# Release signals for the gather and one-hot buffers in the four edge passes

A Trainium2 kernel in raw Bass, reviewed for correctness before it was run.

## The reference

~~~python
import numpy as np
import jax
import jax.numpy as jnp
def _softmax(x, axis=-1):
    return jax.nn.softmax(x, axis=axis)
def _gelu(x):
    return jax.nn.gelu(x, approximate=True)
def _silu(x):
    return jax.nn.silu(x)
def _sigmoid(x):
    return jax.nn.sigmoid(x)
def _layernorm(x, axis=-1, eps=1e-05):
    m = jnp.mean(x, axis=axis, keepdims=True)
    v = jnp.var(x, axis=axis, keepdims=True)
    return (x - m) / jnp.sqrt(v + eps)
def _scatter_add(tgt, idx, src, axis=0):
    return tgt.at[idx].add(src)
def _segment_sum(src, seg, n):
    return jax.ops.segment_sum(src, seg, n)
kernel_name = 'mk_gnn_resnorm_d4_gnn_r8_40c523'
def setup_inputs(seed: int=0):
    np.random.seed(seed)
    _w = jnp.asarray
    def _rec_inputs():
        import jax
        import jax.numpy as jnp
        _gk = jax.random.key(seed)
        x = -0.0001006 + 1 * jax.random.normal(jax.random.fold_in(_gk, 1), (6250, 96), jnp.float32)
        _s = jax.random.randint(jax.random.fold_in(_gk, 2), (50000,), 0, 6250, jnp.int32)
        _d = jax.random.randint(jax.random.fold_in(_gk, 3), (50000,), 0, 6250, jnp.int32)
        _loop = jnp.arange(6250, dtype=jnp.int32)
        src = jnp.concatenate([_s, _d, _loop])
        dst = jnp.concatenate([_d, _s, _loop])
        _o = jnp.argsort(dst, stable=True)
        src = src[_o]
        dst = dst[_o]
        edge_attr_96 = 5.93493e-05 + 1.00006 * jax.random.normal(jax.random.fold_in(_gk, 12), (106250, 96), jnp.float32)
        edge_weight = jax.random.uniform(jax.random.fold_in(_gk, 14), (106250,), jnp.float32, 0.0, 0.999998)
        return (x, src, dst, edge_attr_96, edge_weight)
    x, src, dst, edge_attr_96, edge_weight = _rec_inputs()
    def _L0_gnn_setup():
        import jax, jax.numpy as jnp
        import numpy as np
        N_NODES = 6250
        N_EDGES = 100000
        IN_DIM = 96
        NUM_HEADS = 8
        HEAD_DIM = IN_DIM // NUM_HEADS
        key = jax.random.key(seed)
        ks = jax.random.split(key, 11)
        s = 1.0 / np.sqrt(IN_DIM)
        return {'x': jax.random.normal(ks[0], (N_NODES, IN_DIM), dtype=jnp.float32), 'edge_index': jax.random.randint(ks[1], (2, N_EDGES), 0, N_NODES, dtype=jnp.int64), 'edge_attr': jax.random.normal(ks[2], (N_EDGES, IN_DIM), dtype=jnp.float32), 'Wq': jax.random.normal(ks[3], (IN_DIM, IN_DIM), dtype=jnp.float32) * s, 'bq': jax.random.normal(ks[4], (IN_DIM,), dtype=jnp.float32) * s, 'Wk': jax.random.normal(ks[5], (IN_DIM, IN_DIM), dtype=jnp.float32) * s, 'bk': jax.random.normal(ks[6], (IN_DIM,), dtype=jnp.float32) * s, 'We': jax.random.normal(ks[7], (IN_DIM, IN_DIM), dtype=jnp.float32) * s, 'be': jax.random.normal(ks[8], (IN_DIM,), dtype=jnp.float32) * s, 'Wv': jax.random.normal(ks[9], (IN_DIM, IN_DIM), dtype=jnp.float32) * s, 'bv': jax.random.normal(ks[10], (IN_DIM,), dtype=jnp.float32) * s}
    _L0_gnn_all = _L0_gnn_setup()
    _L0_gnn_in = {k: v for k, v in _L0_gnn_all.items() if k in ('Wq', 'bq', 'Wk', 'bk', 'We', 'be', 'Wv', 'bv')}
    del _L0_gnn_all
    def _L1_gnn_setup():
        import jax, jax.numpy as jnp
        import numpy as np
        N_NODES = 12500
        N_EDGES = 100000
        D = 96
        BN_EPS = 1e-05
        LEAKY_SLOPE = 0.01
        def _batch_norm(h, gamma, beta):
            mu = h.mean(axis=0)
            var = jnp.mean(jnp.square(h - mu), axis=0)
            return gamma * (h - mu) * jax.lax.rsqrt(var + BN_EPS) + beta
        def _forward(x, edge_index, W_self1, W_neigh1, W_pool, b_pool, W_self2, W_neigh2, g1, beta1, g2, beta2):
            src, dst = (edge_index[0], edge_index[1])
            n = x.shape[0]
            deg = jax.ops.segment_sum(jnp.ones((src.shape[0],), x.dtype), dst, num_segments=n)
            agg_sum = jax.ops.segment_sum(x[src], dst, num_segments=n)
            h_mean = agg_sum / jnp.maximum(deg, 1.0)[:, None]
            out1 = x @ W_self1 + h_mean @ W_neigh1
            out1 = _batch_norm(out1, g1, beta1)
            hp = jax.nn.relu(x @ W_pool + b_pool)
            agg_max = jax.ops.segment_max(hp[src], dst, num_segments=n)
            h_max = jnp.where(deg[:, None] > 0, agg_max, 0.0)
            out2 = x @ W_self2 + h_max @ W_neigh2
            out2 = _batch_norm(out2, g2, beta2)
            return jax.nn.leaky_relu(out1 + out2, negative_slope=LEAKY_SLOPE)
        key = jax.random.key(seed)
        ks = jax.random.split(key, 9)
        x = jax.random.normal(ks[0], (N_NODES, D), dtype=jnp.float32)
        edge_index = jax.random.randint(ks[1], (2, N_EDGES), 0, N_NODES, dtype=jnp.int64)
        s = 0.05
        return {'x': x, 'edge_index': edge_index, 'W_self1': jax.random.normal(ks[2], (D, D), dtype=jnp.float32) * s, 'W_neigh1': jax.random.normal(ks[3], (D, D), dtype=jnp.float32) * s, 'W_pool': jax.random.normal(ks[4], (D, D), dtype=jnp.float32) * s, 'b_pool': jax.random.normal(ks[5], (D,), dtype=jnp.float32) * s, 'W_self2': jax.random.normal(ks[6], (D, D), dtype=jnp.float32) * s, 'W_neigh2': jax.random.normal(ks[7], (D, D), dtype=jnp.float32) * s, 'g1': jnp.ones((D,), jnp.float32), 'beta1': jnp.zeros((D,), jnp.float32), 'g2': jnp.ones((D,), jnp.float32), 'beta2': jnp.zeros((D,), jnp.float32)}
    _L1_gnn_all = _L1_gnn_setup()
    _L1_gnn_in = {k: v for k, v in _L1_gnn_all.items() if k in ('W_self1', 'W_neigh1', 'W_pool', 'b_pool', 'W_self2', 'W_neigh2', 'g1', 'beta1', 'g2', 'beta2')}
    del _L1_gnn_all
    def _L2_gnn_setup():
        import jax, jax.numpy as jnp
        import numpy as np
        N_NODES = 6250
        N_EDGES = 100000
        D_IN = 96
        D_OUT = 96
        key = jax.random.key(seed)
        k1, k2, k3, k4 = jax.random.split(key, 4)
        feat = jax.random.normal(k1, (N_NODES, D_IN), dtype=jnp.float32)
        std = (2.0 / (D_IN + D_OUT)) ** 0.5
        weight = jax.random.normal(k2, (D_IN, D_OUT), dtype=jnp.float32) * std
        bias = jnp.zeros((D_OUT,), dtype=jnp.float32)
        src = jax.random.randint(k3, (N_EDGES,), 0, N_NODES, dtype=jnp.int64)
        dst = jax.random.randint(k4, (N_EDGES,), 0, N_NODES, dtype=jnp.int64)
        return {'feat': feat, 'weight': weight, 'bias': bias, 'src': src, 'dst': dst}
    _L2_gnn_all = _L2_gnn_setup()
    _L2_gnn_in = {k: v for k, v in _L2_gnn_all.items() if k in ('weight', 'bias')}
    del _L2_gnn_all
    def _L3_gnn_setup():
        import jax, jax.numpy as jnp
        import numpy as np
        LN_EPS = 1e-05
        N_NODES = 6250
        N_EDGES = 100000
        IN_DIM = 96
        OUT_DIM = 96
        key = jax.random.key(seed)
        k = jax.random.split(key, 5)
        x = jax.random.normal(k[0], (N_NODES, IN_DIM), dtype=jnp.float32)
        edge_index = jax.random.randint(k[1], (2, N_EDGES), 0, N_NODES, dtype=jnp.int64 if jax.config.read('jax_enable_x64') else jnp.int32)
        edge_weight = jax.random.uniform(k[2], (N_EDGES,), dtype=jnp.float32)
        W = jax.random.normal(k[3], (IN_DIM, OUT_DIM), dtype=jnp.float32) / np.sqrt(IN_DIM)
        bias = jnp.zeros((OUT_DIM,), dtype=jnp.float32)
        gamma = jnp.ones((OUT_DIM,), dtype=jnp.float32)
        beta = jnp.zeros((OUT_DIM,), dtype=jnp.float32)
        return {'x': x, 'edge_index': edge_index, 'edge_weight': edge_weight, 'W': W, 'bias': bias, 'gamma': gamma, 'beta': beta}
    _L3_gnn_all = _L3_gnn_setup()
    _L3_gnn_in = {k: v for k, v in _L3_gnn_all.items() if k in ('W', 'bias', 'gamma', 'beta')}
    del _L3_gnn_all
    return {'x': x, 'src': src, 'dst': dst, 'edge_attr_96': edge_attr_96, 'edge_weight': edge_weight, 'L0_gnn_Wq': _L0_gnn_in['Wq'], 'L0_gnn_bq': _L0_gnn_in['bq'], 'L0_gnn_Wk': _L0_gnn_in['Wk'], 'L0_gnn_bk': _L0_gnn_in['bk'], 'L0_gnn_We': _L0_gnn_in['We'], 'L0_gnn_be': _L0_gnn_in['be'], 'L0_gnn_Wv': _L0_gnn_in['Wv'], 'L0_gnn_bv': _L0_gnn_in['bv'], 'L1_gnn_W_self1': _L1_gnn_in['W_self1'], 'L1_gnn_W_neigh1': _L1_gnn_in['W_neigh1'], 'L1_gnn_W_pool': _L1_gnn_in['W_pool'], 'L1_gnn_b_pool': _L1_gnn_in['b_pool'], 'L1_gnn_W_self2': _L1_gnn_in['W_self2'], 'L1_gnn_W_neigh2': _L1_gnn_in['W_neigh2'], 'L1_gnn_g1': _L1_gnn_in['g1'], 'L1_gnn_beta1': _L1_gnn_in['beta1'], 'L1_gnn_g2': _L1_gnn_in['g2'], 'L1_gnn_beta2': _L1_gnn_in['beta2'], 'L2_gnn_weight': _L2_gnn_in['weight'], 'L2_gnn_bias': _L2_gnn_in['bias'], 'L3_gnn_W': _L3_gnn_in['W'], 'L3_gnn_bias': _L3_gnn_in['bias'], 'L3_gnn_gamma': _L3_gnn_in['gamma'], 'L3_gnn_beta': _L3_gnn_in['beta']}
def reference(x, src, dst, edge_attr_96, edge_weight, L0_gnn_Wq, L0_gnn_bq, L0_gnn_Wk, L0_gnn_bk, L0_gnn_We, L0_gnn_be, L0_gnn_Wv, L0_gnn_bv, L1_gnn_W_self1, L1_gnn_W_neigh1, L1_gnn_W_pool, L1_gnn_b_pool, L1_gnn_W_self2, L1_gnn_W_neigh2, L1_gnn_g1, L1_gnn_beta1, L1_gnn_g2, L1_gnn_beta2, L2_gnn_weight, L2_gnn_bias, L3_gnn_W, L3_gnn_bias, L3_gnn_gamma, L3_gnn_beta):
    import jax
    import jax.numpy as jnp
    def _L0_gnn_ref(x, edge_index, edge_attr, Wq, bq, Wk, bk, We, be, Wv, bv):
        import jax, jax.numpy as jnp
        import numpy as np
        N_NODES = 6250
        N_EDGES = 100000
        IN_DIM = 96
        NUM_HEADS = 8
        HEAD_DIM = IN_DIM // NUM_HEADS
        N = x.shape[0]
        H, D = (NUM_HEADS, HEAD_DIM)
        Q_h = (x @ Wq + bq).reshape(N, H, D)
        K_h = (x @ Wk + bk).reshape(N, H, D)
        V_h = (x @ Wv + bv).reshape(N, H, D)
        E = (edge_attr @ We + be).reshape(-1, H, D)
        src_idx = edge_index[0]
        dst_idx = edge_index[1]
        src = K_h[src_idx]
        dest = Q_h[dst_idx]
        score = src * dest / jnp.sqrt(jnp.asarray(D, x.dtype))
        score = score * E
        score = jnp.exp(jnp.clip(score.sum(-1, keepdims=True), -5.0, 5.0))
        msg = V_h[src_idx] * score
        wV = jax.ops.segment_sum(msg, dst_idx, num_segments=N)
        Z = jax.ops.segment_sum(score, dst_idx, num_segments=N)
        h_out = wV / (Z + 1e-06)
        return h_out.reshape(N, H * D)
    def _L1_gnn_ref(x, edge_index, W_self1, W_neigh1, W_pool, b_pool, W_self2, W_neigh2, g1, beta1, g2, beta2):
        import jax, jax.numpy as jnp
        import numpy as np
        N_NODES = 12500
        N_EDGES = 100000
        D = 96
        BN_EPS = 1e-05
        LEAKY_SLOPE = 0.01
        def _batch_norm(h, gamma, beta):
            mu = h.mean(axis=0)
            var = jnp.mean(jnp.square(h - mu), axis=0)
            return gamma * (h - mu) * jax.lax.rsqrt(var + BN_EPS) + beta
        def _forward(x, edge_index, W_self1, W_neigh1, W_pool, b_pool, W_self2, W_neigh2, g1, beta1, g2, beta2):
            src, dst = (edge_index[0], edge_index[1])
            n = x.shape[0]
            deg = jax.ops.segment_sum(jnp.ones((src.shape[0],), x.dtype), dst, num_segments=n)
            agg_sum = jax.ops.segment_sum(x[src], dst, num_segments=n)
            h_mean = agg_sum / jnp.maximum(deg, 1.0)[:, None]
            out1 = x @ W_self1 + h_mean @ W_neigh1
            out1 = _batch_norm(out1, g1, beta1)
            hp = jax.nn.relu(x @ W_pool + b_pool)
            agg_max = jax.ops.segment_max(hp[src], dst, num_segments=n)
            h_max = jnp.where(deg[:, None] > 0, agg_max, 0.0)
            out2 = x @ W_self2 + h_max @ W_neigh2
            out2 = _batch_norm(out2, g2, beta2)
            return jax.nn.leaky_relu(out1 + out2, negative_slope=LEAKY_SLOPE)
        return _forward(x, edge_index, W_self1, W_neigh1, W_pool, b_pool, W_self2, W_neigh2, g1, beta1, g2, beta2)
    def _L2_gnn_ref(feat, weight, bias, src, dst):
        import jax, jax.numpy as jnp
        import numpy as np
        N_NODES = 6250
        N_EDGES = 100000
        D_IN = 96
        D_OUT = 96
        N = feat.shape[0]
        ones = jnp.ones(src.shape[0], dtype=feat.dtype)
        out_deg = jax.ops.segment_sum(ones, src, num_segments=N)
        in_deg = jax.ops.segment_sum(ones, dst, num_segments=N)
        ci = jnp.clip(out_deg, 1.0, None) ** (-0.5)
        cj = jnp.clip(in_deg, 1.0, None) ** (-0.5)
        msg = feat[src] * ci[src, None]
        agg = jax.ops.segment_sum(msg, dst, num_segments=N) * cj[:, None]
        h = jnp.where(in_deg[:, None] > 0, agg, feat)
        return jnp.matmul(h, weight) + bias
    def _L3_gnn_ref(x, edge_index, edge_weight, W, bias, gamma, beta):
        import jax, jax.numpy as jnp
        import numpy as np
        LN_EPS = 1e-05
        N_NODES = 6250
        N_EDGES = 100000
        IN_DIM = 96
        OUT_DIM = 96
        h = x @ W
        src, dst = (edge_index[0], edge_index[1])
        msgs = h[src] * edge_weight[:, None]
        agg = jax.ops.segment_sum(msgs, dst, num_segments=x.shape[0])
        y = agg + bias
        mu = jnp.mean(y, axis=-1, keepdims=True)
        var = jnp.mean(jnp.square(y - mu), axis=-1, keepdims=True)
        y = (y - mu) * jax.lax.rsqrt(var + LN_EPS)
        return y * gamma + beta
    edge_index = jnp.stack([src, dst])
    x = _layernorm(x + _L0_gnn_ref(x, edge_index, edge_attr_96, L0_gnn_Wq, L0_gnn_bq, L0_gnn_Wk, L0_gnn_bk, L0_gnn_We, L0_gnn_be, L0_gnn_Wv, L0_gnn_bv), axis=-1)
    x = _layernorm(x + _L1_gnn_ref(x, edge_index, L1_gnn_W_self1, L1_gnn_W_neigh1, L1_gnn_W_pool, L1_gnn_b_pool, L1_gnn_W_self2, L1_gnn_W_neigh2, L1_gnn_g1, L1_gnn_beta1, L1_gnn_g2, L1_gnn_beta2), axis=-1)
    x = _layernorm(x + _L2_gnn_ref(x, L2_gnn_weight, L2_gnn_bias, src, dst), axis=-1)
    x = _layernorm(x + _L3_gnn_ref(x, edge_index, edge_weight, L3_gnn_W, L3_gnn_bias, L3_gnn_gamma, L3_gnn_beta), axis=-1)
    return x
_drawn_inputs = setup_inputs
def setup_inputs(seed=0):
    import zlib
    import numpy as np
    out = dict(_drawn_inputs(seed))
    spreads = {'L1_gnn_g1': (1.0, 0.2),
     'L1_gnn_beta1': (0.0, 0.1),
     'L1_gnn_g2': (1.0, 0.2),
     'L1_gnn_beta2': (0.0, 0.1),
     'L2_gnn_bias': (0.0, 0.1),
     'L3_gnn_bias': (0.0, 0.349),
     'L3_gnn_gamma': (1.0, 0.2),
     'L3_gnn_beta': (0.0, 0.1)}
    factors = {'L1_gnn_b_pool': 24.0}
    for name, (base, spread) in spreads.items():
        noise = np.random.default_rng([zlib.crc32(name.encode()), seed]).standard_normal(out[name].shape)
        drawn = base * np.exp(spread * noise) if base else spread * noise
        out[name] = jnp.asarray(drawn.astype(out[name].dtype))
    for name, factor in factors.items():
        out[name] = (out[name] * factor).astype(out[name].dtype)
    return out
~~~

## The kernel before

This version passed the check below.

Parts that the change does not touch are left out, as marked.

~~~python
from contextlib import ExitStack
import concourse.bass as bass
from concourse import mybir
P = 128
TQ = 4
QE = TQ * P
GQ = 4
GP = GQ // 2
CT = 4
CN = CT * P
HEADS = 8
RJ = 8
LN_EPS = 1e-5
BN_EPS = 1e-5
BN_DIM = 6
ALU = mybir.AluOpType
ACT = mybir.ActivationFunctionType
F32 = mybir.dt.float32
BF16 = mybir.dt.bfloat16
I32 = mybir.dt.int32
AX_X = mybir.AxisListType.X
def node_tiles(n):
# ... lines 23 to 47 left out
def gnn_kernel(nc, N, E, dims, a):
    F = dims["F"]
    NT, QT, ET = node_tiles(N), q_tiles(N), edge_tiles(E)
    NP, NPQ, EP = NT * P, QT * P, ET * P
    NQ, NG = ET // TQ, ET // TQ // GQ
    NC = -(-NT // CT)
    QC = -(-QT // CT)
    RP = ET // RJ
    D = F // HEADS
    F1 = F + 1
    KV, PAIR = 2 * F, 2 * F
    SC = F + HEADS
    AGG = SC + 1
    ACC = NP + QE
    KB = 8
# ... lines 63 to 73 left out
    TAIL = ready(0) // GQ
# ... lines 75 to 78 left out
    with ctx:
        def sb(name, shape, dt=F32):
            return ctx.enter_context(nc.sbuf_tensor(name, shape, dt))
        def sem(name):
            return ctx.enter_context(nc.semaphore(name))
        def sems(name, n):
            return [sem(f"{name}{m}") for m in range(n)]
        def dram(name, shape, dt=F32):
            return nc.dram_tensor(name, shape, dt, kind="Internal").ap()
        kv_table = dram("kv_table", (NP, KV))
        q_table = dram("q_table", (NPQ, F))
        pair_table = dram("pair_table", (NP, PAIR))
        ci_table = dram("ci_table", (NP, F))
        h_table = dram("h_table", (NP, F))
        rank_rows = dram("rank_rows", (NQ, QE), BF16)
        keep_rows = dram("keep_rows", (NQ, QE), BF16)
# ... lines 95 to 174 left out
        W = RJ * P
        prep = [spare[:, at + m * W:at + (m + 1) * W] for m in range(3)]
        assert at + 3 * W + ET + 2 * NQ <= 2 * NP
        QB = 4
# ... lines 179 to 192 left out
        bank = [ctx.enter_context(nc.psum_tensor(f"bank{n}", [P, 512], F32)) for n in range(8)]
# ... lines 194 to 221 left out
        prod_step, prod_done, score_step, clip_done, exp_done, msg_done = (
            sem(n) for n in ("prod_step", "prod_done", "score_step", "clip_done", "exp_done", "msg_done"))
        turn_done, scan_done, back_done, peak_done, last_done, sel_done, hot_done, hist_done = (
            sem(n) for n in ("turn_done", "scan_done", "back_done", "peak_done", "last_done", "sel_done", "hot_done", "hist_done"))
        max_held, max_copied = sem("max_held"), sem("max_copied")
        edge_sems = [sem(n) for n in ("same_done", "agg_done", "held", "copied")]
        class Pass:
            def __init__(self, n):
                self.n = n
                self.same_done, self.agg_done, self.held, self.copied = (Signal(x, n * NQ) for x in edge_sems)
                self.rows = n * NG * 16 * TQ
        passes = [Pass(n) for n in range(4)]
        a_turned, a_sum, a_scale, a_x, a_turned_x, a_cols, a_pool, a_relu = (
            sem(f"a_{n}") for n in ("turned", "sum", "scale", "x", "turned_x", "cols", "pool", "relu"))
        node_var, node_dev = sem("node_var"), sem("node_dev")
        a_var, c_var, d_var, e_var = (Signal(node_var, m * NC) for m in range(4))
# ... lines 238 to 242 left out
        deg_done, deg_turned, deg_copied, deg_out, deg_in_wide = (
            sem(f"deg_{n}") for n in ("done", "turned", "copied", "out", "in_wide"))
        b_mean, b_mm, b_stat = sem("b_mean"), sem("b_mm"), sem("b_stat")
        b_copy, bn_done, c_part, c_both, c_slope, c_turned = (
# ... lines 247 to 252 left out
        QUERIES = 6
        PREP = 16
        FOLD = PREP + 6
# ... lines 256 to 263 left out
        PLAIN = [(0, 1, False, True), (1, TAIL, True, True), (TAIL, NG, False, True)]
        FIRST = [(0, PREP // GQ, False, True), (PREP // GQ, TAIL, True, True), (TAIL, NG, False, True)]
        SIDE = NT // GQ
        WITH_SIDE = [(0, 1, False, True), (1, SIDE, True, True), (SIDE, SIDE + 1, False, True),
# ... lines 268 to 272 left out
        NODES = "targets are sorted node numbers, and every node has an edge"
        LATE = NQ - TAIL * GQ - 1
        COUNT = -(-LATE // GQ)
        COUNTED = [(0, COUNT, False, True), (COUNT, TAIL, True, True), (TAIL, NG, False, True)]
# ... lines 277 to 310 left out
        def store_pair(sp, c):
            n = len(tiles_of(c))
            wait(sp, a_x, c + 1)
            sp.dma_start(rows_of(pair_table, c, 0, F), x_nodes[:, c * CT:c * CT + n, :]).then_inc(x_outs[c % 2], 16)
            wait(sp, a_relu, c + 1)
            sp.dma_start(rows_of(pair_table, c, F, PAIR), half[:, c % 2, 0:n, :]).then_inc(relu_outs[c % 2], 16)
        def store_h(sp, c):
            wait(sp, d_table, c + 1)
            sp.dma_start(rows_of(h_table, c, 0, F), half[:, c % 2, 0:len(tiles_of(c)), :]).then_inc(d_outs[c % 2], 16)
        def store_out(sp, c):
            wait(sp, e_table, c + 1)
# ... lines 322 to 324 left out
        def _(sp):
# ... lines 326 to 434 left out
            for c in range(NC):
                wait(sp, c_table, c + 1)
                sp.dma_start(rows_of(ci_table, c, 0, F), half[:, c % 2, 0:len(tiles_of(c)), :]).then_inc(c_outs[c % 2], 16)
            sp.dma_start(weight_col[:], a["weight_cols"]).then_inc(s_weight, 16)
            for slot in range(NQ + 2):
                for c in ripe(slot, 2):
                    store_h(sp, c)
            for slot in range(NQ + 3):
                for c in ripe(slot, 3):
                    store_out(sp, c)
            for b in range(2):
                wait(sp, e_outs[b], 16 * len(range(b, NC, 2)))
        def edge_pass_pool(pool, table, width, freed):
            for q in range(NQ):
                k = q % GQ
                wait(pool, freed, q - GQ + 1)
                for j in range(TQ):
                    t = q * TQ + j
                    pool.indirect_dma_start(rows[:, k, j, 0:width], None, table,
                                            bass.IndirectOffsetOnAxis(ap=src_idx[:, t:t + 1], axis=0)).then_inc(rows_in[k], 16)
        @block.gpsimd
        def _(pool):
            pool.memset(ident[:], 0.0).then_inc(made, 1)
            pool.wait_ge(made, 1)
            pool.affine_select(out=ident[:], in_=ident[:], compare_op=ALU.not_equal, fill=1.0, base=0,
                               pattern=[[-1, P]], channel_multiplier=1).then_inc(made, 1)
            pool.iota(iota_s[:], [[1, P]], base=0, channel_multiplier=0, allow_small_or_imprecise_dtypes=True).then_inc(made_col, 1)
            pool.iota(iota_col[:], [[0, 1]], base=0, channel_multiplier=1, allow_small_or_imprecise_dtypes=True).then_inc(made_col, 1)
            pool.wait_ge(made_col, 2)
            for n, (tile, value) in enumerate(((x_cols[F:F1, 4 * CN:NPQ], 1.0), (msg[:, :, :, SC:AGG], 1.0), (acc[:, KB * CT * KV:ACC], 0.0), (x_turn[F:F1, :], 1.0))):
                wait(pool, ready_p, n)
                pool.memset(tile, value).then_inc(ready_p, 1)
            pool.wait_ge(ready_p, 4)
            pool.wait_ge(s_src, 16)
            for b in range(KB):
                wait(pool, kv_outs[b], 16 * len(range(b, NC, KB)))
            edge_pass_pool(pool, kv_table, KV, msg_done)
            for b in range(2):
                wait(pool, x_outs[b], 16 * len(range(b, NC, 2)))
                wait(pool, relu_outs[b], 16 * len(range(b, NC, 2)))
            edge_pass_pool(pool, pair_table, PAIR, passes[1].agg_done)
            for c in range(NC):
                wait(pool, c_both, c + 1)
                pool.tensor_scalar(chunk(acc_max, c), chunk(acc, c), 0.0, -0.99, ALU.min, ALU.mult).then_inc(c_slope, 1)
                wait(pool, c_slope, c + 1)
                pool.tensor_tensor(chunk(acc, c), chunk(acc, c), chunk(acc_max, c), ALU.add).then_inc(c_leak, 1)
            for b in range(2):
                wait(pool, c_outs[b], 16 * len(range(b, NC, 2)))
            edge_pass_pool(pool, ci_table, F, passes[2].agg_done)
            for b in range(2):
                wait(pool, d_outs[b], 16 * len(range(b, NC, 2)))
            edge_pass_pool(pool, h_table, F, passes[3].agg_done)
        @block.tensor
        def _(pe):
            pe.wait_ge(s_kv, 16)
            for c in range(NC):
                for m, lo in enumerate((0, 1, 4, 7, 10)):
                    if c == lo:
                        pe.wait_ge(x_in[m], 16)
                pe.wait_ge(ready_v, 2 if c == 0 else 3)
                if c == 4:
                    pe.wait_ge(ready_p, 1)
                wait(pe, kv_act, c - 1)
                wait(pe, kv_dve, upper(c - 2))
                for m, t in enumerate(tiles_of(c)):
                    mm = pe.matmul(bank[2 * (c % 2) + m // 2][:, (m % 2) * KV:(m % 2 + 1) * KV], x_cols[:, t * P:(t + 1) * P],
                                   w_kv, start=True, stop=True)
                mm.then_inc(kv_mm, 1)
            pe.wait_ge(s_weights, 16)
            def queries(c):
                wait(pe, q_scaled, c - 1)
                for m, t in enumerate(tiles_of(c, QT)):
                    mm = pe.matmul(bank[5 + c % 2][:, m * F:(m + 1) * F], x_cols[:, t * P:(t + 1) * P], w_q, start=True, stop=True)
                mm.then_inc(q_mm, 1)
            for c in range(QUERIES):
                queries(c)
            pe.wait_ge(kv_act, NC)
            pe.wait_ge(kv_dve, upper(NC - 1))
            def turn_weights():
                pe.wait_ge(made, 2)
                pe.wait_ge(prep_done, 1)
                pe.wait_ge(s_rows, 16 * 6)
                pe.wait_ge(s_beta, 16)
                pe.wait_ge(q_scaled, QC)
                pe.transpose(bank[6][0:F, 0:F1], w_2, ident[0:F1, 0:F1])
                pe.matmul(bank[5][0:F, 0:F], center[:], w_3, start=True, stop=True).then_inc(turned_w, 1)
# ... lines 521 to 528 left out
            def window(out, nrow, at, left, right):
# ... lines 530 to 532 left out
                return mm
            s0 = passes[0]
            def factors(q, i, k, js):
                if 0 in js:
# ... lines 537 to 545 left out
            def aggregate0(q, k):
                at = offsets(q)
                wait(pe, same0_ready, q + 1)
                wait(pe, msg_done, q + 1)
                wait(pe, s0.copied, q)
                window(bank[4], AGG, at, lambda j: msg[:, k % 2, j, :], lambda j: same[:, k % 2, j, :]).then_inc(s0.agg_done.sem, 1)
            same0_ready = s0.same_done
            def turn_sums(c):
                wait(pe, s0.copied, ready(c) + 1)
                wait(pe, a_sum, c)
                pe.wait_ge(rhs_done, 1)
# ... lines 557 to 607 left out
            pe.transpose(bank[5][0:NT, 0:P], r_deg, ident[:]).then_inc(deg_turned, 1)
            s1 = passes[1]
            def turn_rows(q, i, k):
                wait(pe, rows_in[k], s1.rows + (i + 1) * 16 * TQ)
                wait(pe, scan_done, q - 1)
                for j in range(TQ):
                    tr = pe.transpose(bank[k % 2][0:F, j * P:(j + 1) * P], rows[:, k, j, F:PAIR], ident[:])
                tr.then_inc(turn_done, 1)
            def back(q, k):
# ... lines 617 to 621 left out
            def sums(q, k, at):
                wait(pe, s1.same_done, q + 1)
                wait(pe, s1.copied, q)
                window(bank[2], F, at, lambda j: rows[:, k, j, 0:F], lambda j: same[:, k % 2, j, :]).then_inc(s1.agg_done.sem, 1)
            def count(q, k):
                for _, n, half_of in count_of(q, k):
# ... lines 628 to 632 left out
            def select(q, k, at):
                wait(pe, peak_done, q + 1)
                wait(pe, last_done, q + 1)
                wait(pe, max_copied, q)
                window(bank[4], F, at, lambda j: peak[:, j, :], lambda j: last[:, k % 2, j, :]).then_inc(sel_done, 1)
            def norm_first(c):
                here = slice(c * CN, c * CN + len(tiles_of(c)) * P)
# ... lines 640 to 644 left out
            def norm_second(c):
                here = slice(c * CN, c * CN + len(tiles_of(c)) * P)
                out = bank[5][0:F, 0:len(tiles_of(c)) * P]
                wait(pe, max_copied, ready(c) + 1)
                wait(pe, b_copy, 2 * c + 1)
                pe.matmul(out, w_s2, x_turn[0:F, here], start=True, stop=False)
# ... lines 651 to 683 left out
            def spread(s, q, i, k):
                at = offsets(q)
                wait(pe, s.same_done, q + 1)
                wait(pe, rows_in[k], s.rows + (i + 1) * 16 * TQ)
                wait(pe, s.copied, q - 1)
                window(bank[2 + 2 * (k % 2)], F, at, lambda j: rows[:, k, j, 0:F], lambda j: same[:, k % 2, j, :]).then_inc(s.agg_done.sem, 1)
            pair_of_banks = ((bank[0], bank[1]), (bank[5], bank[6]))
            def products(c, nrow, rhs, freed, done):
# ... lines 692 to 695 left out
                mm.then_inc(done, 1)
            s2 = passes[2]
            pe.wait_ge(ones_row, 1)
            def third_pass(i, kind):
                for k in range(GQ):
# ... lines 701 to 705 left out
                    if static(q):
                        for c in ripe(q, 1):
                            wait(pe, s2.copied, ready(c) + 1)
                            products(c, F, rhs_4, d_sum, d_mm)
                    spread(s2, q, i, k)
                    if side_tile(q, kind):
                        wait(pe, u_cols, q + 1)
                        pe.matmul(bank[3][:, P:P + 2 * F], x_two_t[:, k % 2, :], rhs_u[:], start=True, stop=True).then_inc(u_mm, 1)
            rolled(pe, third_pass, WITH_SIDE)
            for c in ripe(NQ, 1):
                wait(pe, s2.copied, ready(c) + 1)
                products(c, F, rhs_4, d_sum, d_mm)
            s3 = passes[3]
            pe.wait_ge(ones_row, 2)
            def fourth_pass(i, kind):
                for k in range(GQ):
                    q = i * GQ + k
                    if static(q):
                        for c in ripe(q, 1):
                            wait(pe, s3.copied, ready(c) + 1)
                            products(c, F1, rhs_5, e_sum, e_mm)
                    spread(s3, q, i, k)
            rolled(pe, fourth_pass, PLAIN)
            for c in ripe(NQ, 1):
                wait(pe, s3.copied, ready(c) + 1)
                products(c, F1, rhs_5, e_sum, e_mm)
        @block.scalar
        def _(act):
# ... lines 734 to 752 left out
            def copy_folded():
# ... lines 754 to 757 left out
                act.copy(rhs_5[:, 0:F], bank[6][0:F1, F:2 * F]).then_inc(rhs_done, 1)
            def spread(q, k, dst, nrow, src, part, summed, held, copied):
                first = nc.values_load(starts[0:1, bass.ds(q * TQ, 1)], engines=[act.engine], min_val=0, max_val=N,
                                       skip_runtime_bounds_check_because=NODES)
                wait(act, copied, q)
                act.mul(part[0:nrow, k % 2:k % 2 + 1], dst[0:nrow, bass.ds(first, 1)], cont[0:nrow, bass.ds(q, 1)]).then_inc(counts(held), 1)
                wait(act, summed, q + 1)
                act.copy(dst[0:nrow, bass.ds(first + 1, QE - 1)], src[0:nrow, 1:QE])
                wait(act, held, q + 1)
                act.activation(dst[0:nrow, bass.ds(first, 1)], src[0:nrow, 0:1], ACT.Identity,
                               bias=part[0:nrow, k % 2:k % 2 + 1]).then_inc(counts(copied), 1)
            s0 = passes[0]
            act.wait_ge(s_first, 16)
            act.wait_ge(offs_done, 2)
            act.wait_ge(ready_p, 4)
            act.wait_ge(ready_v, 6)
            def spread0(q, k):
                spread(q, k, acc, AGG, bank[4], part_sum, s0.agg_done, s0.held, s0.copied)
            def root(c, var, done, of=None, out=None):
                n = len(tiles_of(c))
# ... lines 778 to 810 left out
            def first_pass(i, kind):
                for k in range(GQ):
# ... lines 813 to 815 left out
                    wait(act, clip_done, q + 1)
                    wait(act, s0.agg_done, q - 1)
                    act.activation(weight_of[k % 2], score[:], ACT.Exp)
                    act.activation(msg[:, k % 2, :, F:SC], score[:], ACT.Exp).then_inc(exp_done, 1)
# ... lines 820 to 836 left out
            act.copy(deg_t[:], bank[5][0:NT, 0:P]).then_inc(deg_copied, 1)
            s1 = passes[1]
            def peaks(q):
                wait(act, back_done, q + 1)
                wait(act, sel_done, q)
                act.copy(peak, quad(bank[3], F)).then_inc(peak_done, 1)
            def keep_part(c, second):
                wait(act, b_mm, 2 * c + 1 + second)
                act.copy(chunk(acc_max if second else acc, c), bank[5][0:F, 0:len(tiles_of(c)) * P]).then_inc(b_copy, 1)
            def second_pass(i, kind):
                for k in range(GQ):
# ... lines 848 to 851 left out
                    if static(q):
                        for c in ripe(q, 2):
                            keep_part(c, 0)
                    spread(q, k, acc, F, bank[2], part_sum, s1.agg_done, s1.held, s1.copied)
                    if behind:
                        spread(q - 1, (k - 1) % GQ, acc_max, F, bank[4], part_max, sel_done, max_held, max_copied)
                    if static(q):
                        for c in ripe(q, 2):
# ... lines 860 to 864 left out
            peaks(NQ - 1)
            spread(NQ - 1, GQ - 1, acc_max, F, bank[4], part_max, sel_done, max_held, max_copied)
            for slot in (NQ, NQ + 1):
                for c in ripe(slot, 2):
# ... lines 869 to 882 left out
            AHEAD = 3
# ... lines 884 to 891 left out
            table3(NC - 1)
            s2 = passes[2]
            def tile_row(t, q):
                return t[:, bass.ds(q, 1), :].rearrange("p o f -> p (o f)")
# ... lines 896 to 904 left out
            def third_pass(i, kind):
                for k in range(GQ):
                    q = i * GQ + k
                    if side_tile(q, kind):
# ... lines 909 to 913 left out
                        act.copy(x_two_t[0:F, k % 2, :], bank[3][0:F, 0:P]).then_inc(u_cols, 1)
                    spread(q, k, acc, F, bank[2 + 2 * (k % 2)], part_sum, s2.agg_done, s2.held, s2.copied)
                    if static(q):
                        nodes4(q)
# ... lines 918 to 922 left out
            for slot in (NQ, NQ + 1):
                nodes4(slot)
            s3 = passes[3]
            def nodes5(slot):
                for c in ripe(slot, 3):
# ... lines 928 to 937 left out
            def fourth_pass(i, kind):
                for k in range(GQ):
                    q = i * GQ + k
                    if side_tile(q, kind):
                        wait(act, v_plus, q + 1)
                        act.activation(tile_row(x_nodes, q), x_plus[:, k % 2, :], ACT.Identity,
                                       bias=s_all[:, bass.ds(q, 1)]).then_inc(v_done, 1)
                    spread(q, k, acc, F, bank[2 + 2 * (k % 2)], part_sum, s3.agg_done, s3.held, s3.copied)
                    if static(q):
                        nodes5(q)
# ... lines 948 to 951 left out
        def _(dve):
# ... lines 953 to 1033 left out
            def one_hot(out, base, values, q, n):
                return dve.tensor_tensor(out, base, over(values[:, bass.ds(q * TQ, TQ)], n), ALU.is_equal)
            s0 = passes[0]
            def picks(q, i, k):
                wait(dve, rank_in[k // 2], (i + 1) * 16)
# ... lines 1039 to 1063 left out
                    dve.wait_ge(s_nodes, 16 * NC)
                wait(dve, a_turned, c + 1)
                st.did(dve.tensor_scalar(z_inv[:, 0:n, :], turned[:, :, F:SC], 1e-6, None, ALU.add))
                dve.tensor_copy(deg_in[:, here], turned[:, :, SC])
                st.settle()
                st.did(dve.reciprocal(z_inv[:, 0:n, :], z_inv[:, 0:n, :]))
                st.settle()
                st.did(dve.tensor_tensor(heads(turned[:, :, 0:F]), heads(turned[:, :, 0:F]),
                                         z_inv[:, 0:n, :].rearrange("p t (h o) -> p t h o", o=1).to_broadcast([P, n, HEADS, D]), ALU.mult))
                wait(dve, a_x, c - 1)
                st.settle()
                st.did(dve.tensor_tensor(h_new[:, c % 2, 0:n, :], turned[:, :, 0:F], x_nodes[:, here, :], ALU.add))
                st.settle()
                dve.sem_inc(a_sum, 1)
                moments_of(c, [h_new[:, c % 2, m, :] for m in range(n)], a_var)
            def scale1(c):
                n = len(tiles_of(c))
                wait(dve, a_x, c - 1)
                norm_of(c, a_dev, small[:, c % 2, 0, 0:n], small[:, c % 2, 1, 0:n])
                dve.sem_inc(a_scale, 1)
            def first_pass(i, kind):
                for k in range(GQ):
                    q = i * GQ + k
                    if not (static(q) and q == NQ - 1):
                        picks(q + 1, i if k < GQ - 1 else i + 1, (k + 1) % GQ)
                    wait(dve, rows_in[k], s0.rows + (i + 1) * 16 * TQ)
                    wait(dve, q_done, q + 1)
                    dve.tensor_tensor(prod[:], quad(bank[2 + k % 2], F), rows[:, k, :, 0:F], ALU.mult).then_inc(prod_step, 1)
                    wait(dve, prod_step, q + 1)
                    dve.tensor_tensor(prod[:], quad(bank[k % 2], F), prod[:], ALU.mult).then_inc(prod_done, 1)
                    wait(dve, prod_done, q + 1)
                    dve.tensor_reduce(score[:], heads(prod[:]), AX_X, ALU.add).then_inc(score_step, 1)
                    wait(dve, score_step, q + 1)
                    dve.tensor_scalar(score[:], score[:], 5.0, -5.0, ALU.min, ALU.max).then_inc(clip_done, 1)
                    wait(dve, s0.agg_done, q - 1)
                    one_hot(same[:, k % 2], iota_over, rank_col, q, P).then_inc(s0.same_done.sem, 1)
                    for c in ripe(q, 2):
                        scale1(c)
                    wait(dve, exp_done, q + 1)
                    dve.tensor_tensor(heads(msg[:, k % 2, :, 0:F]), heads(rows[:, k, :, F:KV]),
                                      weight_of[k % 2].rearrange("p j (h o) -> p j h o", o=1).to_broadcast([P, TQ, HEADS, D]),
                                      ALU.mult).then_inc(msg_done, 1)
                    if static(q):
                        if PREP - 8 <= q < PREP - 4:
                            ends(q - PREP + 8)
                        if PREP - 4 <= q < PREP:
                            sources(q - PREP + 4)
                        if q == FOLD + 3:
                            fold_gamma()
                        for c in ripe(q, 1):
                            nodes1(c)
            picks(0, 0, 0)
            rolled(dve, first_pass, FIRST)
            for slot in (NQ, NQ + 1):
                for c in ripe(slot, 2):
                    scale1(c)
                for c in ripe(slot, 1):
                    nodes1(c)
            st.did(dve.tensor_scalar(deg_in, deg_in, 1.0, None, ALU.max))
            st.settle()
            st.did(dve.reciprocal(r_deg, deg_in))
            st.settle()
            dve.sem_inc(deg_done, 1)
            dve.wait_ge(deg_root, 1)
            st.did(dve.reciprocal(c_in, c_in))
            st.settle()
            s1 = passes[1]
            def means(c):
                wait(dve, s1.copied, ready(c) + 1)
                wait(dve, deg_in_wide, 16)
                dve.tensor_tensor(chunk(acc, c), chunk(acc, c), chunk(r_wide, c), ALU.mult).then_inc(b_mean, 1)
            def node_stats(c):
                wait(dve, b_copy, 2 * c + 2)
                dve.bn_stats(bn_stat[:, 0, c, :], acc[0:F, c * CN:c * CN + valid(c)])
                dve.bn_stats(bn_stat[:, 1, c, :], acc_max[0:F, c * CN:c * CN + valid(c)]).then_inc(b_stat, 1)
            def hots(q, k):
                for of, n, half_of in count_of(q, k):
                    wait(dve, hist_done, n - 1)
                    one_hot(hot_lo[:, half_of], iota_over, src_lo, of, P)
                    one_hot(hot_hi[:, half_of], iota_over_hi, src_hi, of, NT).then_inc(hot_done, 1)
            def second_pass(i, kind):
                for k in range(GQ):
                    q = i * GQ + k
                    wait(dve, s1.agg_done, q - 1)
                    one_hot(same[:, k % 2], iota_over, rank_col, q, P).then_inc(s1.same_done.sem, 1)
                    wait(dve, sel_done, q - 1)
                    one_hot(last[:, k % 2], iota_over, rank_last, q, P).then_inc(last_done, 1)
                    hots(q, k)
                    wait(dve, keep_in[k // 2], (i + 1) * 16)
                    wait(dve, turn_done, q + 1)
                    wait(dve, scan_done, q)
                    wait(dve, back_done, q - 1)
                    dve.tensor_tensor_scan(scanned[:, k % 2, :], keep_row[:, k, :], bank[k % 2][0:F, :],
                                           0.0 if static(q) and q == 0 else scanned[:, (k - 1) % 2, QE - 1:QE],
                                           ALU.mult, ALU.max).then_inc(scan_done, 1)
                    if static(q):
                        for c in ripe(q, 1):
                            means(c)
                        for c in ripe(q, 3):
                            node_stats(c)
                        if q == NQ - 3:
                            wait(dve, hist_done, NQ)
                            dve.tensor_scalar(c_out, hist, 1.0, None, ALU.max).then_inc(ci_in, 1)
            rolled(dve, second_pass, COUNTED)
            for slot in (NQ, NQ + 1, NQ + 2):
                for c in ripe(slot, 1):
                    means(c)
                for c in ripe(slot, 3):
                    node_stats(c)
            wait(dve, b_stat, NC)
            for m in range(2):
                ins = dve.bn_aggr(bn_mv[:, m, :], bn_stat[:, m].rearrange("p c s -> p (c s)"))
            ins.then_inc(bn_var, 1)
            dve.wait_ge(bn_dev, 1)
            st.did(dve.reciprocal(bn_a[:, 0:2], bn_a[:, 0:2]))
            st.settle()
            st.did(dve.tensor_tensor(bn_a[:, 0:2], bn_a[:, 0:2], bn_par[:, 0:2], ALU.mult))
            st.settle()
            st.did(dve.tensor_tensor(bn_a[:, 2:4], bn_mv[:, :, 0], bn_a[:, 0:2], ALU.mult))
            st.settle()
# ... lines 1184 to 1204 left out
                n = len(tiles_of(c))
                here = slice(c * CT, c * CT + n)
                if c + 2 < NC:
                    both(c + 2)
                wait(dve, c_turned, c + 1)
                st.did(dve.tensor_tensor(x_nodes[:, here, :], bank[(0, 1, 5, 6)[c % 4]][:, 0:n * F].rearrange("p (t w) -> p t w", t=n),
                                         x_nodes[:, here, :], ALU.add))
                st.settle()
                dve.sem_inc(c_act, 1)
                moments_of(c, [x_nodes[:, t, :] for t in tiles_of(c)], c_var)
                if c > 0:
                    scale3(c - 1)
            scale3(NC - 1)
            s2 = passes[2]
            dve.memset(x_two_t[F:F1, :, :], 1.0).then_inc(ones_row, 1)
            dve.memset(acc[F:F1, 0:NP], 1.0).then_inc(ones_row, 1)
            def nodes4(c):
                tiles = tiles_of(c)
                wait(dve, u_done, NT)
                wait(dve, d_mm, c + 1)
                for m, t in enumerate(tiles):
                    b = (bank[0], bank[1], bank[5], bank[6])[2 * (c % 2) + m // 2][:, (m % 2) * 2 * F:(m % 2 + 1) * 2 * F]
                    ins = dve.scalar_tensor_tensor(out=xu[:, t, :], in0=b, scalar=c_in[:, t:t + 1], in1=xu[:, t, :], op0=ALU.mult, op1=ALU.add)
                st.did(ins)
                st.settle()
                dve.sem_inc(d_sum, 1)
                moments_of(c, [xu[:, t, 0:F] for t in tiles], d_var)
            def scale4(c):
                here = slice(c * CT, c * CT + len(tiles_of(c)))
                norm_of(c, d_dev, r_all[:, here], s_all[:, here])
                dve.sem_inc(d_scale, 1)
            def third_pass(i, kind):
                for k in range(GQ):
                    q = i * GQ + k
                    wait(dve, s2.agg_done, q - 1)
                    one_hot(same[:, k % 2], iota_over, rank_col, q, P).then_inc(s2.same_done.sem, 1)
                    if static(q):
                        for c in ripe(q, 2):
                            scale4(c)
                        for c in ripe(q, 1):
                            nodes4(c)
            rolled(dve, third_pass, PLAIN)
            for slot in (NQ, NQ + 1):
                for c in ripe(slot, 2):
                    scale4(c)
                for c in ripe(slot, 1):
                    nodes4(c)
            s3 = passes[3]
            def centred(c):
                return [(bank[0], bank[1], bank[5], bank[6])[2 * (c % 2) + m // 2][:, (m % 2) * 2 * F:(m % 2 + 1) * 2 * F]
                        for m in range(len(tiles_of(c)))]
            def nodes5(c):
                wait(dve, v_done, NT)
                wait(dve, e_mm, c + 1)
                moments_of(c, [b[:, 0:F] for b in centred(c)], e_var)
            def sum5(c):
                tiles = tiles_of(c)
                norm_of(c, e_dev, r_all[:, c * CT:c * CT + len(tiles)], None)
                wait(dve, e_table, c - 1)
                for m, t in enumerate(tiles):
                    ins = dve.scalar_tensor_tensor(out=h_new[:, c % 2, m, :], in0=centred(c)[m][:, F:2 * F], scalar=r_all[:, t:t + 1],
                                                   in1=x_nodes[:, t, :], op0=ALU.mult, op1=ALU.add)
                st.did(ins)
                st.settle()
                dve.sem_inc(e_sum, 1)
                for m in range(len(tiles)):
                    ins = dve.bn_stats(stats_2[:, c % 2, m, :], h_new[:, c % 2, m, :])
                st.did(ins)
                st.settle()
                for m in range(len(tiles)):
                    ins = dve.bn_aggr(moments_2[:, c % 2, m, :], stats_2[:, c % 2, m, :])
                ins.then_inc(e_var_2, 1)
            def scale5(c):
                n = len(tiles_of(c))
                wait(dve, e_dev_2, c + 1)
                wait(dve, e_table, c - 1)
                st.did(dve.reciprocal(small[:, c % 2, 0, 0:n], dev_2[:, c % 2, 0:n]))
                st.settle()
                dve.scalar_tensor_tensor(out=small[:, c % 2, 1, 0:n], in0=moments_2[:, c % 2, 0:n, 0], scalar=-1.0,
                                         in1=small[:, c % 2, 0, 0:n], op0=ALU.mult, op1=ALU.mult).then_inc(e_scale, 1)
            def nodes5_at(slot):
                for c in ripe(slot, 3):
                    scale5(c)
                for c in ripe(slot, 2):
                    sum5(c)
                for c in ripe(slot, 1):
                    nodes5(c)
            def fourth_pass(i, kind):
                for k in range(GQ):
                    q = i * GQ + k
                    wait(dve, s3.agg_done, q - 1)
                    for j in range(TQ):
                        at = bass.ds(q * TQ + j, 1)
                        ins = dve.tensor_scalar(same[:, k % 2, j, :], iota_s[:], rank_col[:, at], weight_col[:, at], ALU.is_equal, ALU.mult)
                    ins.then_inc(s3.same_done.sem, 1)
                    if side_tile(q, kind):
                        wait(dve, v_done, q - 1)
                        dve.scalar_tensor_tensor(out=x_plus[:, k % 2, :], in0=xu[:, bass.ds(q, 1), 0:F].rearrange("p o f -> p (o f)"),
                                                 scalar=r_all[:, bass.ds(q, 1)], in1=beta_row, op0=ALU.mult, op1=ALU.add).then_inc(v_plus, 1)
                    if static(q):
                        nodes5_at(q)
            dve.wait_ge(s_weight, 16)
            rolled(dve, fourth_pass, WITH_SIDE)
            for slot in (NQ, NQ + 1, NQ + 2):
                nodes5_at(slot)
_MATRICES = [('L0_gnn_Wk', 'L0_gnn_bk'), ('L0_gnn_Wv', 'L0_gnn_bv'), ('L0_gnn_Wq', 'L0_gnn_bq'), ('L0_gnn_We', 'L0_gnn_be'),
             ('L1_gnn_W_pool', 'L1_gnn_b_pool'), ('L2_gnn_weight', 'L2_gnn_bias'), ('L1_gnn_W_self1', None),
             ('L1_gnn_W_self2', None), ('L1_gnn_W_neigh1', None), ('L1_gnn_W_neigh2', None), ('L3_gnn_W', None)]
_COLUMNS = ['L1_gnn_g1', 'L1_gnn_g2', 'L1_gnn_beta1', 'L1_gnn_beta2']
_ROWS = ['L2_gnn_bias', 'L3_gnn_bias', 'L3_gnn_gamma', 'L3_gnn_beta']
def laid_out(inputs):
    import numpy as np
    x = np.asarray(inputs["x"])
    src, dst = np.asarray(inputs["src"]), np.asarray(inputs["dst"])
    attr, weight = np.asarray(inputs["edge_attr_96"]), np.asarray(inputs["edge_weight"])
    n, f = x.shape
    e = src.shape[0]
    nt, qt, et = node_tiles(n), q_tiles(n), edge_tiles(e)
    def padded(v, rows, value):
        out = np.full((rows,) + v.shape[1:], value, v.dtype)
        out[:v.shape[0]] = v
        return out
    xp = padded(x, qt * P, 0)
    dp = padded(dst, et * P, n)
    before = np.full((et * P,), -1, dst.dtype)
# ... lines 1330 to 1351 left out
def kernel(**inputs):
# ... lines 1353 to 1356 left out
    args = {name: nc.dram_tensor("in_" + name, v.shape, mybir.dt.from_np(v.dtype), kind="ExternalInput").ap()
            for name, v in arrays.items()}
    nt = node_tiles(n)
    args["out"] = nc.dram_tensor("out", (P, nt, f), F32, kind="ExternalOutput").ap()
# ... lines 1361 to 1364 left out
~~~

## The change

Among the SBUF buffers that the edge passes recycle are gathered `rows`, the one-hot `same`, and in the second pass the one-hot `last`. Pass 0's `rows` aside, the change ties their reuse to the scalar engine's completed write-back of a group (`copied`, `max_copied`) instead of the matmul that read them (`agg_done`, `sel_done`). At each changed wait a buffer is then refilled only after its group has been folded into the accumulator of that path; in passes 2 and 3 one signal, `copied`, marks a group as finished for Pool and Vector as well as for PE.

~~~diff
--- before.py
+++ after.py
@@ -471,20 +471,20 @@
             edge_pass_pool(pool, kv_table, KV, msg_done)
             for b in range(2):
                 wait(pool, x_outs[b], 16 * len(range(b, NC, 2)))
                 wait(pool, relu_outs[b], 16 * len(range(b, NC, 2)))
-            edge_pass_pool(pool, pair_table, PAIR, passes[1].agg_done)
+            edge_pass_pool(pool, pair_table, PAIR, passes[1].copied)
             for c in range(NC):
                 wait(pool, c_both, c + 1)
                 pool.tensor_scalar(chunk(acc_max, c), chunk(acc, c), 0.0, -0.99, ALU.min, ALU.mult).then_inc(c_slope, 1)
                 wait(pool, c_slope, c + 1)
                 pool.tensor_tensor(chunk(acc, c), chunk(acc, c), chunk(acc_max, c), ALU.add).then_inc(c_leak, 1)
             for b in range(2):
                 wait(pool, c_outs[b], 16 * len(range(b, NC, 2)))
-            edge_pass_pool(pool, ci_table, F, passes[2].agg_done)
+            edge_pass_pool(pool, ci_table, F, passes[2].copied)
             for b in range(2):
                 wait(pool, d_outs[b], 16 * len(range(b, NC, 2)))
-            edge_pass_pool(pool, h_table, F, passes[3].agg_done)
+            edge_pass_pool(pool, h_table, F, passes[3].copied)
         @block.tensor
         def _(pe):
             pe.wait_ge(s_kv, 16)
             for c in range(NC):
@@ -1094,9 +1094,9 @@
                     wait(dve, prod_done, q + 1)
                     dve.tensor_reduce(score[:], heads(prod[:]), AX_X, ALU.add).then_inc(score_step, 1)
                     wait(dve, score_step, q + 1)
                     dve.tensor_scalar(score[:], score[:], 5.0, -5.0, ALU.min, ALU.max).then_inc(clip_done, 1)
-                    wait(dve, s0.agg_done, q - 1)
+                    wait(dve, s0.copied, q - 1)
                     one_hot(same[:, k % 2], iota_over, rank_col, q, P).then_inc(s0.same_done.sem, 1)
                     for c in ripe(q, 2):
                         scale1(c)
                     wait(dve, exp_done, q + 1)
@@ -1143,11 +1143,11 @@
                     one_hot(hot_hi[:, half_of], iota_over_hi, src_hi, of, NT).then_inc(hot_done, 1)
             def second_pass(i, kind):
                 for k in range(GQ):
                     q = i * GQ + k
-                    wait(dve, s1.agg_done, q - 1)
+                    wait(dve, s1.copied, q - 1)
                     one_hot(same[:, k % 2], iota_over, rank_col, q, P).then_inc(s1.same_done.sem, 1)
-                    wait(dve, sel_done, q - 1)
+                    wait(dve, max_copied, q - 1)
                     one_hot(last[:, k % 2], iota_over, rank_last, q, P).then_inc(last_done, 1)
                     hots(q, k)
                     wait(dve, keep_in[k // 2], (i + 1) * 16)
                     wait(dve, turn_done, q + 1)
@@ -1235,9 +1235,9 @@
                 dve.sem_inc(d_scale, 1)
             def third_pass(i, kind):
                 for k in range(GQ):
                     q = i * GQ + k
-                    wait(dve, s2.agg_done, q - 1)
+                    wait(dve, s2.copied, q - 1)
                     one_hot(same[:, k % 2], iota_over, rank_col, q, P).then_inc(s2.same_done.sem, 1)
                     if static(q):
                         for c in ripe(q, 2):
                             scale4(c)
@@ -1291,9 +1291,9 @@
                     nodes5(c)
             def fourth_pass(i, kind):
                 for k in range(GQ):
                     q = i * GQ + k
-                    wait(dve, s3.agg_done, q - 1)
+                    wait(dve, s3.copied, q - 1)
                     for j in range(TQ):
                         at = bass.ds(q * TQ + j, 1)
                         ins = dve.tensor_scalar(same[:, k % 2, j, :], iota_s[:], rank_col[:, at], weight_col[:, at], ALU.is_equal, ALU.mult)
                     ins.then_inc(s3.same_done.sem, 1)
~~~

## The check

The check is the build for the chip, then a run in the instruction-level simulator with its race detector on. The run must end, and the outputs must be finite and agree with the reference within bounds. The ways it can end:

A. it passes
B. a data race: two accesses to the same memory (SBUF, PSUM or DRAM) that nothing orders, a PSUM bank conflict among them
C. a semaphore race: a wait that different increments can meet, or an increment or clear that is not ordered with a wait and can change what the wait sees
D. deadlock or hang: instructions wait on each other for ever, whether the build finds the cycle, the simulator stops, or the run times out
E. NaN or inf turns up in an output or on the way
F. wrong values: finite, but they differ from the reference by more than the check allows
G. a read of memory that was never written or still holds another tile's data, or an access out of bounds
H. the build refuses the kernel: no space, an operand or instruction that the hardware rules do not allow, or a check of the builder such as low-precision accumulation
I. the chip stops the program with an error

## The review, before the run

The change adds no access and moves no buffer. It replaces one semaphore with a later one in eight waits. Three things can go wrong: the new signal fails to imply the old one, its counts differ, or the tighter edge closes a cycle.

**Does `copied` imply `agg_done`?** In `spread`, ACT executes `wait(act, summed, q + 1)` before the `act.activation(...)` that carries `.then_inc(counts(copied), 1)`. So `copied >= m` means ACT saw `agg_done >= m`, with the same base `n * NQ`. For the max path `summed` is `sel_done`, so `max_copied >= m` implies `sel_done >= m`. Every ordering the old waits gave is kept through ACT.

**Buffers.**
- `same[:, k % 2]`: Vector writes group q after `copied >= q-1`, so window q-2, the last reader of that half, is done. Safe.
- `last[:, k % 2]`: `max_copied >= q-1` covers `select(q-2)`. Safe.
- `rows[:, k]`: Pool waits for `q - GQ + 1`, so group q-4 is finished. In pass 1 the `turn_rows` reads come before `sums` on PE. Safe.
- `msg[:, k % 2, :, 0:F]`: this Vector write relied on the replaced wait in pass 0 and is still covered. ACT keeps its own `wait(act, s0.agg_done, q - 1)` for its `weight_of` and `msg` writes.
- PSUM banks: their reuse waits on `copied` and `max_copied` in PE are untouched.

**Counts.** 106250 edges give ET = 832, NQ = 208 and NG = 52. `spread` runs once per group per pass for the sums, so `copied` gains 208 per pass, matching `Signal(x, n * NQ)`. `max_copied` is used in pass 1 only; the last group is written back after the loop. All increments come from ACT in order, so no foreign increment can meet a wait. Negative thresholds at q = 0 take the same path as before.

**Deadlock** is the main risk, because Vector's distance ahead of ACT shrinks.
- Pass 0: one_hot(q) now needs spread0(q-2). `nodes1` at the end of trip q already needs `a_turned`, hence `s0.copied >= q` when a chunk has ready(c) = q-1. So spread0(q-1) must precede the ACT wait for clip(q+1), and spread0(q-2) the one for clip(q). Vector's `clip_done` comes before the new wait. Scale or node work of trip q belongs to chunks that themselves need spread0(q-2) or later, so ACT cannot be waiting for it earlier.
- Pass 1: this is the tightest edge. last(q) needs the max spread of q-2, which ACT runs in trip q-1 after `spread(q - 1)` on `acc`. That needs same(q-1), last(q-2) and scan(q-2), all from Vector trips at or before q-1, and PE's back(q-2). `keep_part(c, 0)` at `ripe(q, 2)` needs `means(c)` from Vector's `ripe(q, 1)`, one trip earlier. `node_stats` at `ripe(q, 3)` needs ACT's preceding trip.
- Passes 2 and 3: same(q) needs ACT's spread of q-2. ACT trip q waits for at most Vector trip q, as with `wait(act, v_plus, q + 1)`. `nodes4` and `nodes5` on ACT follow that trip's spread. No cycle.
- Pool: gather q needs spread(q-4). PE's `turn_rows` of q waits for gather q, which closes no cycle if PE issues `sums` of q-4 ahead of it, as is likely.
- Pass boundaries: ACT finishes each pass's spreads without needing the next pass's Vector or Pool work.

**Other points.** Shapes, dtypes, indices, register expressions and arithmetic are unchanged, so values and initialisation cannot differ. The cost is lost overlap: Vector and Pool start later by an ACT write-back.

The place that deserves the least trust is `wait(dve, max_copied, q - 1)` in the second pass, because the PE trip order there is not shown. A cycle through PE would need it to put work depending on Vector trip q ahead of `sums(q-1)` or `select(q-2)`. The visible waits (`scan_done`, `copied`, `peak_done`) point to a pipeline only one group deep.

Chances: A 93%, B 1.5%, C 1%, D 3.5%, E 0.2%, F 0.3%, G 0.2%, H 0.2%, I 0.1%.

Forecast: A.

## The result

The version passed the check. It also gave the right result on a Trainium2 chip.

## Which parts matter

Each of these was run through the same check:

- the change without its part at lines 1098 to 1098 (from `wait(dve, s0.agg_done, q - 1)`) of the kernel before: passed the check
- the change without its part at lines 1147 to 1149 (from `wait(dve, s1.agg_done, q - 1)`) of the kernel before: passed the check
- the change without its part at lines 1239 to 1239 (from `wait(dve, s2.agg_done, q - 1)`) of the kernel before: passed the check

## Why

The change replaces each old wait with one on a signal that fires later for the same group. Two things had to hold: the later signal had to cover everything the old one covered, and the longer wait could not close a circle.

**Coverage.** In `spread`, the scalar engine runs `wait(act, summed, q + 1)` before the activation that carries `.then_inc(counts(copied), 1)`. When `copied` counts m groups, that engine has already seen m groups on `agg_done`. Every call for the sums passes `agg_done`, and the max path passes `sel_done` with `max_copied`. The increment sits on the engine instruction itself, which the Trainium skill's "PSUM — Partial Sum Buffer" page says fires on completion.

- `same[:, k % 2]` and `last[:, k % 2]` have two halves. Threshold `q - 1` means groups 0 to q-2 are finished, and group q-2 last read the half that group q overwrites.
- `rows[:, k]` has `GQ` = 4 slots. `wait(pool, freed, q - GQ + 1)` means groups 0 to q-4 are finished, and q-4 last used the slot.
- Pass 0's gather keeps `msg_done` and is untouched.

`held` would have been a wrong choice. It is incremented before the `summed` wait, so `held >= q - 1` does not show that window q-2 is done, and `same` could be overwritten under it. Threshold `q - 2` on `copied` would lose the same cover. Neither was run.

**No circle.** Take the sums first. In the third and fourth passes Vector waits, writes `same` of q, then increments `same_done`. On PE `wait(pe, s.same_done, q + 1)` precedes the window, and the scalar write-back follows the window. Vector at q asks for the write-back of q-2, which rests on `same` of q-2, two Vector trips back. Threshold `q + 1` would ask for the write-back of q itself, which needs the `same` not yet written, and would hang. That was not run.

The second pass has less slack than these two. The scalar engine writes back the max of q-2 after it writes back the sums of q-1, so `wait(dve, max_copied, q - 1)` also depends on `same` of q-1. Vector wrote that one trip earlier. It depends on `last` of q-2, two trips earlier, and on peaks of q-2. The last Vector trip, q = 207 if NQ is 208, asks for 206 max write-backs. The one for group 207, done after the loop, is not needed there.

**What the runs decide.** The full version passed, so no circle, race or semaphore clash arose in this build. The three variants that put Vector's old waits back in pass 0, pass 1 or pass 2 also passed. None of those three parts is needed for correctness, which fits a stronger wait replacing a sufficient one.

**Not settled.** No variant tried the three Pool parts or the fourth pass alone. PE's trip order in the second pass, the scalar order around the pass 0 write-back, and `wait`, `Signal`, `ripe` and `edge_tiles` are left out, so the absence of a circle there rests on the run, not on quoted lines. NQ = 208 is inferred from 106250 edges. No timing was shown, so nothing says whether the change is faster or slower.

## On a chip

The version also gave the right result on a Trainium2 chip, so correctness there rests on that run. The orderings traced here are semaphore chains in the code rather than timing assumptions. The chip result shows no timing, so the cost of the later release is open.

## The review in hindsight

The forecast was right. The deciding step was to find `wait(act, summed, q + 1)` ahead of the `copied` increment in `spread`. Together with the matching counts, that shows that the new waits cover the old ones and leaves deadlock as the main risk.

One detail is overstated. The review says the Vector write to `msg` "relied on the replaced wait in pass 0". That write also follows `wait(dve, exp_done, q + 1)`, and the scalar engine raises `exp_done` only after `wait(act, s0.agg_done, q - 1)`. It was covered without the replaced line.

The pass 0 deadlock argument assumes where `spread0` falls in the scalar trip and how `ripe` picks chunks, both in lines left out. The review flagged the hidden PE order in the second pass as the least trusted place, which was fair.

## What to carry to other kernels

When a wait is moved to a later signal, first find the line where the later signal's producer waits for the earlier one. Check that this line comes before the increment, that the increment sits on an engine instruction, and that the counts match; the earlier ordering then reaches the waiter through the producer. Check for circles as well: list what the later signal needs on every engine, and see whether the waiting engine issues its share of it before the wait. A signal from the same helper that fires before that inner wait, such as `held` here, is not a substitute.
